# A change to a kernel

A Trainium2 kernel in raw Bass for eight cores. Each change is traced through the code before it is run; then its result is given, and at the end why.

## The inputs

The reference program's inputs, by name, type and shape, before any split over the cores:

~~~text
L0_attn_x: float32 [8, 2048, 1024]
L0_attn_ln_g: float32 [1024]
L0_attn_ln_b: float32 [1024]
L0_attn_Wx: float32 [1024, 1024]
L0_attn_Ww: float32 [1024, 1024]
L0_attn_bw: float32 [1024]
L0_attn_Wk: float32 [1024, 1024]
L0_attn_Wv: float32 [1024, 1024]
L0_attn_Wr: float32 [1024, 1024]
L0_attn_Wo: float32 [1024, 1024]
L0_ffn_ln_gamma: float32 [1024]
L0_ffn_ln_beta: float32 [1024]
L0_ffn_fc1_q: int32 [1024, 4096]
L0_ffn_fc1_scales: float32 [8, 4096]
L0_ffn_fc1_bias: float32 [4096]
L0_ffn_fc2_q: int32 [4096, 1024]
L0_ffn_fc2_scales: float32 [32, 1024]
L0_ffn_fc2_bias: float32 [1024]
~~~

## The kernel

This version passes the check below. Parts that the changes do not touch are left out, as marked.

~~~python
import itertools
import numpy as np
import ml_dtypes
from contextlib import ExitStack
import concourse.bass as bass
import concourse.mybir as mybir
from concourse.bass_utils import run_bass_kernel_spmd
F32 = mybir.dt.float32
F16 = mybir.dt.float16
BF16 = mybir.dt.bfloat16
I32 = mybir.dt.int32
AF = mybir.ActivationFunctionType
ALU = mybir.AluOpType
D = 1024
NH = 16
L = 128
W = 32
NSUB = 4
EPS = 1e-5
KSL = 8
T = 2048
NCH = T // L
KT_OFF = [0, 32, 96, 192]
KT_SZ = [32, 64, 96, 128]
R_C = 320
DEL_C = 448
EPS_C = 449
ES_C = 450
NE = 454
EST = 456
def build_constants():
    ind = np.triu(np.ones((L, L), np.float32))
    zero = np.zeros(L, np.float32)
    U = np.zeros((L, NE), np.float32)
    for i in range(NSUB):
        ref = ind[:, i * W - 1] if i else zero
        for s in range(KT_SZ[i]):
            U[:, KT_OFF[i] + s] = ind[:, s] - ref
        for t in range(i * W, (i + 1) * W):
            U[:, R_C + t] = ref - ind[:, t]
        U[:, ES_C + i] = -ref
    U[:, DEL_C] = -ind[:, 127]
    U[:, EPS_C] = ind[:, 95] - ind[:, 127]
    msk = (np.arange(L)[:, None] <= np.arange(L)[None, :]).astype(np.float32)
    return dict(c_U=U.astype(np.float16), c_MSK=msk.astype(ml_dtypes.bfloat16),
                c_ID=np.eye(128, dtype=np.float32).astype(ml_dtypes.bfloat16))
PRE = [("K", i) for i in range(8)] + [("Z", i) for i in range(4)] + [("R", i) for i in range(4)]
def slot_fill(s):
    p = s // 2 + 1
    blks = [("V", 2 * s), ("V", 2 * s + 1)]
    if s == 0:
        blks += [("R", 4 + j) for j in range(4)]
    if 0 < s and s + 1 < NCH:
        blks += [("Z", 2 * s + 2), ("Z", 2 * s + 3)]
    if 1 < s and p < NCH // 2:
        blks += [("K" if s % 2 == 0 else "R", 4 * p + j) for j in range(4)]
    return [blks[i:i + 1] for i in range(8)]
FILL = [slot_fill(s) for s in range(NCH)]
ORDER = list(PRE)
for _s in range(NCH):
    if _s:
        ORDER += [("O", 2 * _s - 2), ("O", 2 * _s - 1)]
    ORDER += [blk for pt in FILL[_s] for blk in pt]
ORDER += [("O", 2 * NCH - 2), ("O", 2 * NCH - 1)]
BLK_N = {blk: n for n, blk in enumerate(ORDER)}
NPB = 4
NDQ = 48
NQ2E = NDQ - 32
XT = [[s + 4] if s + 4 < NCH else [] for s in range(NCH)]
DQ_N = [0] + [3] * 11 + [4] * 3 + [3]
DQ = [list(range(sum(DQ_N[:s]), sum(DQ_N[:s + 1]))) for s in range(NCH)]
def build():
    nc = bass.Bass("TRN2", target_bir_lowering=False,
                   dynamic_dma_scratch_size=2048)
    ctx = ExitStack()
    def din(name, shape, dt=F32):
        return nc.dram_tensor(name, shape, dt, kind="ExternalInput").ap()
    x = din("x", [T, D])
    gc, bc = din("gc", [128, KSL]), din("bc", [128, KSL])
    g2c, b2c, b1c = din("g2c", [128, KSL]), din("b2c", [128, KSL]), din("b1c", [128, 32])
    bw = din("bw", [D])
    WxT, Ww = din("WxT", [D, D]), din("Ww", [D, D])
    Wk, Wv, Wr, Wo = (din(n, [D, D]) for n in ("Wk", "Wv", "Wr", "Wo"))
    q1, s1 = din("q1", [D, 4096], I32), din("s1", [8, 4096])
    q2, s2, b2f = din("q2", [4096, D], I32), din("s2", [32, D]), din("b2f", [D])
    c_U = din("c_U", [L, NE], F16)
    c_MSK, c_ID = din("c_MSK", [L, 128], BF16), din("c_ID", [128, 128], BF16)
    out = nc.dram_tensor("out", [T, D], F32, kind="ExternalOutput").ap()
    def dram(name, shape, dt):
        return nc.dram_tensor(name, shape, dt, kind="Internal").ap()
    u_d = dram("u_d", [T, D], F32)
    xn2_d = dram("xn2_d", [T, D], BF16)
    w1_d = dram("w1_d", [128, 32 * D], BF16)
    w2_d = dram("w2_d", [128, 32 * D], BF16)
    s1b_d = dram("s1b_d", [8, 4096], BF16)
    s2b_d = dram("s2b_d", [32, D], BF16)
    ARENA = (nc.sbuf_bytes_remaining - 64) & ~31
    arena = nc.alloc_sbuf_tensor("arena", [128, ARENA], mybir.dt.uint8)
    abase = nc.lookup_mloc(arena).addr
    at = [abase]
    def sb(name, shape, dt):
        o = at[0]
        at[0] = (o + int(np.prod(shape[1:])) * mybir.dt.size(dt) + 31) & ~31
        assert at[0] <= abase + ARENA, (name, at[0] - abase)
        return nc.alloc_sbuf_tensor_at(name, shape, dt, offset=o)
    gcol, bcol = sb("gcol", [128, KSL], F32), sb("bcol", [128, KSL], F32)
    g2col, b2col = sb("g2col", [128, KSL], F32), sb("b2col", [128, KSL], F32)
    b1col = sb("b1col", [128, 32], F32)
    m3c = sb("m3c", [128, 4 * NCH], F32)
    bn1, bn2, bn3 = (sb(f"bn{i}", [128, 12], F32) for i in (1, 2, 3))
    mv1 = [sb(f"mv1{i}", [128, 4], F32) for i in range(2)]
    rs1 = [sb(f"rs1{i}", [128, 2], F32) for i in range(2)]
    mv2 = [sb(f"mv2{i}", [128, 4], F32) for i in range(2)]
    mv3 = [sb(f"mv3{i}", [128, 4], F32) for i in range(2)]
    rs2 = [sb(f"rs2{i}", [128, 1], F32) for i in range(2)]
    nm3 = [sb(f"nm3{i}", [128, 1], F32) for i in range(2)]
    bnst = sb("bnst", [128, 2 * 12], F32)
    mv = sb("mv", [128, 2 * 2], F32)
    rs = sb("rs", [128, 2 * 4], F32)
    nhalf = sb("nhalf", [128, 2], F32)
    cU = sb("cU", [128, NE], F16)
    msk = sb("msk", [128, 128], BF16)
    idn = sb("idn", [128, 128], BF16)
    bwrow = sb("bwrow", [128, D + 128], BF16)
    ones = bwrow[0:1, D:D + 128]
    sc2 = sb("sc2", [128, D], BF16)
    wbase = at[0]
    wK, wR, wM, wV = (sb(n, [128, KSL * D], BF16) for n in ("wK", "wR", "wM", "wV"))
    hbase = at[0]
    vtm = [sb(f"vtm{i}", [128, D], BF16) for i in range(2)]
    ebase = at[0]
    Eb = [sb(f"Eb{i}", [128, KSL, EST], BF16) for i in range(2)]
    ktil = sb("ktil", [128, KSL, 320], BF16)
    rtil = sb("rtil", [128, KSL, 128], BF16)
    rt0 = sb("rt0", [128, KSL, 128], BF16)
    pev = [sb(f"pev{i}", [128, D], BF16) for i in range(2)]
    eend = at[0]
    xn_fm = [None] * 3
    xn_fm[1] = sb("xn_fm1", [128, KSL, 256], BF16)
    xbase = at[0]
    xn_fm[2] = sb("xn_fm2", [128, KSL, 256], BF16)
    xn_fm[0] = sb("xn_fm0", [128, KSL, 256], BF16)
    dbase = at[0]
    xb = [sb(f"xb{i}", [128, D], F32) for i in range(2)]
    zs = [sb(f"zs{i}", [128, 512], F32) for i in range(2)]
    rz = [sb(f"rz{i}", [128, 512], F32) for i in range(1)]
    xn_tm = sb("xn_tm", [128, D], BF16)
    kfm = [sb(f"kfm{i}", [128, KSL, 256], BF16) for i in range(2)]
    rfm = [sb(f"rfm{i}", [128, KSL, 256], BF16) for i in range(2)]
    spb = [sb(f"spb{i}", [128, D], F16) for i in range(2)]
    khtm = sb("khtm", [128, D], BF16)
    S = [sb(f"S{i}", [128, 512], BF16) for i in range(2)]
    Sd = sb("Sd", [128, 512], F32)
    Sa = sb("Sa", [128, 512], F32)
    yfm = [sb(f"yfm{i}", [128, D], BF16) for i in range(2)]
    dqw = [sb(f"dqw{i}", [128, D], BF16) for i in range(2)]
    wO = sb("wO", [128, KSL * D], BF16)
    dend = at[0]
    qbase = at[0]
    dqi = [sb(f"dqi{i}", [128, D], I32) for i in range(3)]
    obase = at[0]
    sc1 = sb("sc1", [128, 4 * D], BF16)
    rbase = at[0]
    xr = [sb(f"xr{i}", [128, D], F32) for i in range(3)]
    xn2b = sb("xn2b", [128, D], BF16)
    xn2f = [sb(f"xn2f{i}", [128, D], BF16) for i in range(2)]
    NRA, NRB = 6, 6
    at[0] = ebase
    wsa = [sb(f"wsa{i}", [128, D], F32) for i in range(NRA)]
    assert at[0] <= eend
    at[0] = qbase
    wsb = [sb(f"wsb{i}", [128, D], F32) for i in range(3)]
    at[0] = rbase
    wsb += [sb(f"wsb{i + 3}", [128, D], F32) for i in range(3)]
    xq = [nc.alloc_sbuf_tensor_at(f"xq{i}", [128, D], F32, offset=nc.lookup_mloc(rfm[i]).addr)
          for i in range(2)]
    at[0] = wbase
    fw1 = sb("fw1", [128, 32 * D], BF16)
    assert at[0] == hbase
    fh = sb("fh", [128, 32 * 512], BF16)
    assert at[0] <= xbase
    at[0] = xbase
# ... lines 183 to 198 left out
    up = nc.alloc_psum_tensor("up", [128, 1024], F32).ap()
    op = nc.alloc_psum_tensor("op", [128, 512], F32).ap()
    pb = [nc.alloc_psum_tensor(f"pb{i}", [128, 512], F32).ap() for i in range(NPB)]
    tb = nc.alloc_psum_tensor("tb", [128, 512], F32).ap()
# ... lines 203 to 205 left out
    def sem(name):
        return ctx.enter_context(nc.semaphore(name))
# ... lines 208 to 247 left out
    def x_home(c):
        if c in (2, 3):
            return xq[c - 2], 1, d_xq[c - 2]
        return xb[c % 2], (c // 2 if c >= 4 else 1), d_x[c % 2]
    def sync_prog(e):
        def x_load(c):
            dst, _, done = x_home(c)
            if c >= 4:
                e.wait_ge(s_xn, 1 + (c - 4) if c < 6 else c - 1)
            e.dma_start(out=dst[:, :], in_=x[L * c:L * (c + 1), :]).then_inc(done, 16)
        def wk_load(n):
            if n >= NRA:
                e.wait_ge(s_ck, n - NRA + 1)
            e.dma_start(out=wsa[n % NRA][:, :],
                        in_=Wk[128 * n:128 * (n + 1), :]).then_inc(d_wa[n % NRA], 16)
        def ww_load(n):
            h, j = n // 4, n % 4
            r = 8 + n
            if r - NRA < 8:
                e.wait_ge(s_ck, r - NRA + 1)
            else:
                e.wait_ge(s_cw, r - NRA - 7)
            e.dma_start(out=wsa[r % NRA][:, :].rearrange("q (a f) -> q a f", a=2),
                        in_=Ww[256 * j:256 * (j + 1), 512 * h:512 * (h + 1)].rearrange(
                            "(a q) f -> q a f", q=128)).then_inc(d_wa[r % NRA], 16)
        def wb_load(n):
            if n >= NRB:
                e.wait_ge(s_cp, n - NRB + 1)
            src = (WxT, Wr, Wv, Wo)[n // 8]
            e.dma_start(out=wsb[n % NRB][:, :],
                        in_=src[128 * (n % 8):128 * (n % 8 + 1), :]).then_inc(d_wb[n % NRB], 16)
# ... lines 279 to 348 left out
    def attn_stores(e, c):
        e.wait_ge(s_u, 2 * (c + 1))
        e.dma_start(out=u_d[L * c:L * (c + 1), :], in_=xr[c % 3][:, :]).then_inc(d_u[c % 3], 16)
        e.wait_ge(s_x2f, c + 1)
        e.dma_start(out=xn2_d[L * c:L * (c + 1), :],
                    in_=xn2f[c % 2][:, :]).then_inc(d_n[c % 2], 16)
    def dq_load(e, t):
        if t < 32:
            blk, j = t // 8, t % 8
            src = q1[128 * j:128 * (j + 1), 1024 * blk:1024 * (blk + 1)]
        else:
            src = q2[128 * (t - 32):128 * (t - 31), :]
        e.dma_start(out=dqi[t % 3][:, :], in_=src).then_inc(d_dqi[t % 3], 16)
    def dq_store(e, t):
        dst = w1_d if t < 32 else w2_d
        e.wait_ge(s_dq, t + 1)
        e.dma_start(out=dst[:, D * (t % 32):D * (t % 32 + 1)],
                    in_=dqw[t % 2][:, :]).then_inc(d_dqw[t % 2], 16)
        if t + 3 < NDQ:
            dq_load(e, t + 3)
    def fx_load(e, g):
        for j in range(4):
            c = 4 * g + j
            e.dma_start(out=fxn2[g % 2][:, :].rearrange("q (s t) -> q s t", s=KSL)
                        [:, :, 128 * j:128 * (j + 1)],
                        in_=xn2_d[L * c:L * (c + 1), :].rearrange(
                            "q (s t) -> q s t", s=KSL)).then_inc(d_fx[g % 2][j], 16)
    def w1_load(e, b):
        for t in range(2):
            e.wait_ge(d_dqw[t], 16 * 4 * (b + 1))
        e.dma_start(out=fw1[:, 8192 * b:8192 * (b + 1)],
                    in_=w1_d[:, 8192 * b:8192 * (b + 1)]).then_inc(d_w1[b], 16)
    def q2_load(e, m):
        e.dma_start(out=q2i[m % NQ2][:, :],
                    in_=q2[128 * (NQ2E + m):128 * (NQ2E + m + 1), :]).then_inc(d_q2[m % NQ2], 16)
    def u_load(e, c):
        e.dma_start(out=fu[c % 3][:, :],
                    in_=u_d[L * c:L * (c + 1), :]).then_inc(d_mi[c % 3], 16)
    def sync_ffn(e):
# ... lines 388 to 409 left out
        for b in range(3):
            e.wait_ge(d_u[b], 16 * (6 if b == 0 else 5))
        for b in range(2):
            e.wait_ge(d_n[b], 16 * 8)
# ... lines 414 to 431 left out
    def tensor_prog(e):
# ... lines 433 to 448 left out
        tensor_xT(e, 3)
        for blk in PRE[4:8]:
            tensor_block(e, blk)
        for k in range(KSL):
            e.wait_ge(s_cp, k + 1)
# ... lines 454 to 473 left out
        e.wait_ge(s_Mev, 16)
        for blk in PRE[8:]:
            tensor_block(e, blk)
        for s in range(NCH):
            tensor_slot(e, s)
        tensor_ffn(e)
    def tensor_xT(e, c):
        e.wait_ge(s_xn, c + 1)
        if 0 < c < 5:
            e.wait_ge(s_xnf, c)
        if c >= 5:
            e.wait_ge(s_S, c - 4)
        for k in range(KSL):
            ins = e.transpose(tbb[:, 128 * k:128 * (k + 1)], xn_tm[:, 128 * k:128 * (k + 1)],
                              idn[:, :])
        ins.then_inc(s_tx, 1)
    def tensor_block(e, blk):
        kd, idx = blk
        n = BLK_N[blk]
        bank = pb[n % NPB]
        if n >= NPB:
            pk, pi = ORDER[n - NPB]
            e.wait_ge(s_free[pk], pi + 1)
        if kd == "O":
            c, h = idx // 2, idx % 2
            e.wait_ge(s_y, 2 * c + 2)
            if idx == 0:
                e.wait_ge(s_cp, 26)
                e.wait_ge(s_co, 6)
            for k in range(KSL):
                ins = e.matmul(bank, yfm[c % 2][:, 128 * k:128 * (k + 1)],
                               wO[:, D * k + 512 * h:D * k + 512 * (h + 1)], start=(k == 0),
                               stop=(k == KSL - 1), skip_group_check=True)
        elif kd in "ZV":
            c, h = idx // 2, idx % 2
            w = wM if kd == "Z" else wV
            e.wait_ge(s_xnf, c + 1)
            if kd == "Z" and idx == 0:
                e.wait_ge(s_bw, 2)
            if kd == "V" and idx == 0:
                e.wait_ge(s_cp, 24)
            xs = xn_fm[(c // 2) % 3]
            t0 = 128 * (c % 2)
            for k in range(KSL):
                ins = e.matmul(bank, xs[:, k, t0:t0 + 128],
                               w[:, D * k + 512 * h:D * k + 512 * (h + 1)], start=(k == 0),
                               stop=(k == KSL - 1 and kd == "V"), skip_group_check=True)
            if kd == "Z":
                ins = e.matmul(bank, ones, bwrow[0:1, 512 * h:512 * (h + 1)], start=False,
                               stop=True, skip_group_check=True)
        else:
            p, m = idx // 4, idx % 4
            w = wK if kd == "K" else wR
            e.wait_ge(s_xnf, 2 * p + 2)
            if kd == "R" and idx == 0:
                e.wait_ge(s_cp, 16)
            for q in range(2):
                f0 = 128 * (2 * m + q)
                for k in range(KSL):
                    ins = e.matmul(bank[:, 256 * q:256 * (q + 1)], w[:, D * k + f0:D * k + f0 + 128],
                                   xn_fm[p % 3][:, k, :], start=(k == 0), stop=(k == KSL - 1),
                                   skip_group_check=True)
        ins.then_inc(s_mm[kd], 1)
    def tensor_E(e, c, sl):
        if sl < 2:
            if c:
                e.wait_ge(s_pe, 2 * c)
        else:
            e.wait_ge(s_E, 8 * c + sl - 1)
        e.wait_ge(s_sp, 2 * c + 1 + sl // 4)
        e.matmul(up[:, 512 * (sl % 2):512 * (sl % 2) + NE], spb[c % 2][:, 128 * sl:128 * (sl + 1)],
                 cU[:, :], start=True, stop=True, skip_group_check=True).then_inc(s_Emm, 1)
    def tensor_P(e, c, hh):
        e.wait_ge(s_kt, 8 * c + 4 * (hh + 1))
        e.wait_ge(s_rt, 2 * c + hh + 1)
        if hh:
            e.wait_ge(s_pe, 2 * c + 1)
        else:
            e.wait_ge(s_E, 8 * c + 8)
        for i in range(NSUB):
            sr = KT_SZ[i]
            for q in range(4):
                sl = 4 * hh + q
                for u in range(2):
                    ins = e.matmul(up[0:sr, 512 * u + 128 * q + 32 * i:512 * u + 128 * q + 32 * i + 32],
                                   ktil[64 * u:64 * u + 64, sl, KT_OFF[i]:KT_OFF[i] + sr],
                                   rtil[64 * u:64 * u + 64, sl, 32 * i:32 * i + 32],
                                   start=True, stop=True, skip_group_check=True)
        ins.then_inc(s_P, 1)
    def tensor_PV(e, c, hh):
        e.wait_ge(s_r0, 2 * c + hh + 1)
        if c or hh:
            e.wait_ge(s_y, 2 * c + hh)
        if c:
            e.wait_ge(s_S, c)
        e.wait_ge(s_v, 2 * c + 2)
        for q in range(4):
            sl = 4 * hh + q
            for u in range(2):
                e.matmul(op[64 * u:64 * u + 64, 128 * q:128 * (q + 1)],
                         S[c % 2][64 * u:64 * u + 64, 64 * sl:64 * (sl + 1)],
                         rt0[64 * u:64 * u + 64, sl, :], start=(q == 0), stop=False,
                         skip_group_check=True)
        e.wait_ge(s_pe, 2 * c + hh + 1)
        for q in range(4):
            sl = 4 * hh + q
            for u in range(2):
                h = 2 * sl + u
                ins = e.matmul(op[64 * u:64 * u + 64, 128 * q:128 * (q + 1)],
                               vtm[c % 2][:, 64 * h:64 * (h + 1)],
                               pev[hh][:, 512 * u + 128 * q:512 * u + 128 * (q + 1)],
                               start=False, stop=(q == 3), skip_group_check=True)
        ins.then_inc(s_PV, 1)
    def tensor_kT(e, c):
        if c:
            e.wait_ge(s_x2f, c)
        elif XT[c]:
            e.wait_ge(s_xnf, XT[c][0] + 1)
        for k in range(KSL):
            ins = e.transpose(tbb[:, 128 * k:128 * (k + 1)], ktil[:, k, 192:320], idn[:, :])
        ins.then_inc(s_tk, 1)
    def tensor_sadd(e, c):
        e.wait_ge(s_kh, c + 1)
        for h in range(NH):
            ins = e.matmul(tb[64 * (h % 2):64 * (h % 2) + 64, 64 * (h // 2):64 * (h // 2) + 64],
                           khtm[:, 64 * h:64 * (h + 1)], vtm[c % 2][:, 64 * h:64 * (h + 1)],
                           start=True, stop=True, skip_group_check=True)
        ins.then_inc(s_sa, 1)
    def tensor_x2T(e, c):
        e.wait_ge(s_x2, c + 1)
        if c == NCH - 1:
            e.wait_ge(s_x2f, c)
        elif XT[c + 1]:
            e.wait_ge(s_xnf, XT[c + 1][0] + 1)
        else:
            e.wait_ge(s_S, c + 1)
        for k in range(KSL):
            ins = e.transpose(tbb[:, 128 * k:128 * (k + 1)], xn2b[:, 128 * k:128 * (k + 1)],
                              idn[:, :])
        ins.then_inc(s_tx2, 1)
    def tensor_slot(e, s):
        def fill(i):
            for blk in FILL[s][i]:
                tensor_block(e, blk)
        tensor_E(e, s, 0)
        tensor_E(e, s, 1)
        if s:
            tensor_block(e, ("O", 2 * s - 2))
            tensor_block(e, ("O", 2 * s - 1))
        tensor_E(e, s, 2)
        tensor_E(e, s, 3)
        fill(0)
        tensor_E(e, s, 4)
        tensor_E(e, s, 5)
        fill(1)
        tensor_E(e, s, 6)
        tensor_E(e, s, 7)
        fill(2)
        for c in XT[s]:
            tensor_xT(e, c)
        fill(3)
        tensor_P(e, s, 0)
        fill(4)
        tensor_PV(e, s, 0)
        tensor_P(e, s, 1)
        if s:
            tensor_x2T(e, s - 1)
        fill(5)
        tensor_PV(e, s, 1)
        if s + 1 < NCH:
            tensor_kT(e, s)
        fill(6)
        if s + 1 < NCH:
            tensor_sadd(e, s)
        fill(7)
    def tensor_ffn(e):
        e.wait_ge(s_pe, 2 * NCH)
        for g in range(4):
            fx = fxn2[g % 2]
            for n in range(32):
                N = 32 * g + n
                if N == 2:
                    tensor_block(e, ("O", 2 * NCH - 2))
                    tensor_block(e, ("O", 2 * NCH - 1))
                    e.wait_ge(s_y, 2 * NCH)
                if N == 12:
                    tensor_x2T(e, NCH - 1)
                if N >= 3:
                    e.wait_ge(s_silu, N - 2)
                if g == 0 and n % 8 == 0:
                    e.wait_ge(d_w1[n // 8], 16)
                for k in range(KSL):
                    if n == 0:
                        e.wait_ge(s_fx, KSL * g + k + 1)
                    c0 = 8192 * (n // 8) + 1024 * k + 128 * (n % 8)
                    ins = e.matmul(f1b[N % 3], fw1[:, c0:c0 + 128],
                                   fx[:, 512 * k:512 * (k + 1)], start=(k == 0),
                                   stop=(k == KSL - 1), skip_group_check=True)
                ins.then_inc(s_f1, 1)
            if g == 0:
                e.wait_ge(s_v, 2 * NCH)
                e.wait_ge(s_u, 2 * NCH)
            for j in range(4):
                for hf in range(2):
                    i = 2 * (4 * g + j) + hf
                    if i >= 4:
                        e.wait_ge(s_t, i - 3)
                    for k in range(32):
                        if j == 0 and hf == 0:
                            e.wait_ge(s_silu, 32 * g + k + 1)
                        if i == 0 and k < NQ2E and k % 4 == 0:
                            e.wait_ge(d_w2[k // 4], 16)
                        if i == 0 and k >= NQ2E:
                            e.wait_ge(s_dq, NDQ + k - NQ2E + 1)
                        ins = e.matmul(pb[i % 4], fh[:, 512 * k + 128 * j:512 * k + 128 * (j + 1)],
                                       fw2[:, D * k + 512 * hf:D * k + 512 * (hf + 1)],
                                       start=(k == 0), stop=(k == 31), skip_group_check=True)
                    ins.then_inc(s_f2, 1)
    def vector_prog(e):
        e.memset(ones, 1.0).then_inc(s_init, 1)
        e.memset(nhalf[:, :], -0.5).then_inc(s_init, 1)
        e.memset(S[0][:, :], 0.0).then_inc(s_init, 1)
        vector_ln1(e, 0)
        for c in range(3):
            vector_ln1(e, c + 1)
            vector_xnf(e, c)
        vector_xnf(e, 3)
        e.wait_ge(d_bw, 32)
        for h in range(2):
            e.tensor_copy(out=bwrow[0:1, 512 * h:512 * (h + 1)],
                          in_=zs[h][0:1, :]).then_inc(s_bw, 1)
        for n in range(8):
            h, j = n // 4, n % 4
            r = 8 + n
            e.wait_ge(d_wa[r % NRA], 16 * (r // NRA + 1))
            e.tensor_copy(out=wV[:, 2 * D * j:2 * D * (j + 1)].rearrange("q (a f) -> q a f", a=2)
                          [:, :, 512 * h:512 * (h + 1)],
                          in_=wsa[r % NRA][:, :].rearrange("q (a f) -> q a f", a=2)).then_inc(s_cw, 1)
        vector_ln1(e, 4)
        for blk in PRE:
            vector_block(e, blk)
        for s in range(NCH):
            vector_slot(e, s)
        vector_ln2(e, NCH - 1)
        vector_u(e, NCH - 1)
        for m in range(4):
            vector_dequant2(e, m)
        vector_x2f(e, NCH - 1)
        for m in range(4, 32 - NQ2E):
            vector_dequant2(e, m)
        vector_ffn(e)
    def vector_ln1(e, c):
        m = mv1[c % 2]
        xt, n, landed = x_home(c)
        e.wait_ge(landed, 16 * n)
        for h in range(2):
            e.bn_stats(out=bn1[:, 6 * h:6 * h + 6],
                       in_=xt[:, 512 * h:512 * (h + 1)]).then_inc(s_b1, 1)
        e.wait_ge(s_b1, 3 * c + 2)
        if c >= 2:
            e.wait_ge(s_p1, 2 * (c - 1))
        e.bn_aggr(out=m[:, 0:2], in_=bn1[:, :]).then_inc(s_b1, 1)
        e.wait_ge(s_b1, 3 * c + 3)
        e.tensor_scalar(out=m[:, 2:3], in0=m[:, 1:2], scalar1=(1.0 + EPS), scalar2=EPS * EPS,
                        op0=ALU.mult, op1=ALU.add).then_inc(s_v1, 1)
    def vector_xnf(e, c):
        p = c // 2
        t0 = 128 * (c % 2)
        e.wait_ge(s_tx, c + 1)
# ... lines 743 to 750 left out
        ins.then_inc(s_xnf, 1)
    def vector_block(e, blk):
        kd, idx = blk
        bank = pb[BLK_N[blk] % NPB]
        c, h = idx // 2, idx % 2
        if kd == "Z":
            e.wait_ge(s_zl, idx + 1)
            if c >= 2:
                e.wait_ge(s_Emm, 8 * (c - 1))
            e.scalar_tensor_tensor(out=spb[c % 2][:, 512 * h:512 * (h + 1)], in0=bank, scalar=0.0,
                                   in1=zs[idx % 2][:, :], op0=ALU.max,
                                   op1=ALU.add).then_inc(s_sp, 1)
    def vector_kt(e, c, hh):
        p, t0 = c // 2, 128 * (c % 2)
        a, b = 4 * hh, 4 * hh + 4
        Ec = Eb[c % 2]
        e.wait_ge(s_E, 8 * c + b)
        e.wait_ge(s_k, 4 * p + 2 * (hh + 1))
        e.wait_ge(s_r, 4 * p + 2 * (hh + 1))
        if c:
            e.wait_ge(s_P, 2 * c - 1 + hh)
            if hh == 0:
                e.wait_ge(s_tk, c)
                e.wait_ge(s_r0, 2 * c)
        for i in range(NSUB):
            e.tensor_mul(out=ktil[:, a:b, KT_OFF[i]:KT_OFF[i] + KT_SZ[i]],
                         in0=kfm[p % 2][:, a:b, t0:t0 + KT_SZ[i]],
                         in1=Ec[:, a:b, KT_OFF[i]:KT_OFF[i] + KT_SZ[i]]).then_inc(s_kt, 1)
        e.tensor_mul(out=rtil[:, a:b, :], in0=rfm[p % 2][:, a:b, t0:t0 + 128],
                     in1=Ec[:, a:b, R_C:R_C + 128]).then_inc(s_rt, 1)
    def vector_pe(e, c, hh):
        e.wait_ge(s_P, 2 * c + hh + 1)
        if c:
            e.wait_ge(s_PV, 2 * c - 1 + hh)
        e.tensor_tensor(out=pev[hh][:, :].rearrange("q (n t) -> q n t", t=128),
                        in0=up.rearrange("q (n t) -> q n t", t=128),
                        in1=msk[:, :].unsqueeze(1).broadcast_to([128, 8, 128]),
                        op=ALU.mult).then_inc(s_pe, 1)
    def vector_state(e, c):
        e.wait_ge(s_sa, c + 1)
        e.tensor_tensor(out=Sa[:, :].rearrange("q (s n) -> q s n", n=64),
                        in0=tb.rearrange("q (s n) -> q s n", n=64),
                        in1=Eb[c % 2][:, :, EPS_C:EPS_C + 1].broadcast_to([128, KSL, 64]),
                        op=ALU.mult).then_inc(s_Sa, 1)
        e.wait_ge(s_Sa, c + 1)
        e.wait_ge(s_Sd, c + 1)
        if c:
            e.wait_ge(s_PV, 2 * c)
        e.tensor_add(out=S[(c + 1) % 2][:, :], in0=Sd[:, :], in1=Sa[:, :]).then_inc(s_S, 1)
    def vector_ln2(e, c):
        m = mv2[c % 2]
        for h in range(2):
            e.wait_ge(s_mm["O"], 2 * c + h + 1)
            e.bn_stats(out=bn2[:, 6 * h:6 * h + 6],
                       in_=pb[BLK_N[("O", 2 * c + h)] % NPB]).then_inc(s_b2, 1)
        e.wait_ge(s_b2, 3 * c + 2)
        if c >= 2:
            e.wait_ge(s_p2, 2 * (c - 1))
        e.bn_aggr(out=m[:, 0:2], in_=bn2[:, :]).then_inc(s_b2, 1)
        e.wait_ge(s_b2, 3 * c + 3)
        e.tensor_scalar_add(out=m[:, 2:3], in0=m[:, 1:2], scalar1=EPS).then_inc(s_v2, 1)
    def vector_u(e, c):
        xu = xr[c % 3]
        e.wait_ge(s_p2, 2 * c + 1)
        e.wait_ge(d_xr[c % 3], 16 * (c // 3 + 1))
        for h in range(2):
            e.scalar_tensor_tensor(out=xu[:, 512 * h:512 * (h + 1)],
                                   in0=pb[BLK_N[("O", 2 * c + h)] % NPB], scalar=rs2[c % 2][:, 0:1],
                                   in1=xu[:, 512 * h:512 * (h + 1)], op0=ALU.mult,
                                   op1=ALU.add).then_inc(s_u, 1)
            e.wait_ge(s_u, 2 * c + h + 1)
            e.bn_stats(out=bn3[:, 6 * h:6 * h + 6],
                       in_=xu[:, 512 * h:512 * (h + 1)]).then_inc(s_b3, 1)
        m = mv3[c % 2]
        e.wait_ge(s_b3, 3 * c + 2)
        if c >= 2:
            e.wait_ge(s_p3, 3 * (c - 1))
        e.bn_aggr(out=m[:, 0:2], in_=bn3[:, :]).then_inc(s_b3, 1)
        e.wait_ge(s_b3, 3 * c + 3)
        e.tensor_scalar_add(out=m[:, 2:3], in0=m[:, 1:2], scalar1=EPS).then_inc(s_v3, 1)
        e.tensor_scalar(out=m[:, 3:4], in0=m[:, 1:2], scalar1=(1.0 + EPS), scalar2=EPS * EPS,
                        op0=ALU.mult, op1=ALU.add).then_inc(s_v3, 1)
    def vector_x2f(e, c):
        e.wait_ge(s_tx2, c + 1)
        if c >= 2:
            e.wait_ge(d_n[c % 2], 16 * (c // 2))
        e.tensor_copy(out=xn2f[c % 2][:, :], in_=tbb[:, :]).then_inc(s_x2f, 1)
    def vector_dequant(e, t):
        b = t % 2
        if t == 0:
            e.wait_ge(d_sc, 32)
        e.wait_ge(d_dqi[t % 3], 16 * (t // 3 + 1))
        if t >= 2:
            e.wait_ge(d_dqw[b], 16 * (t // 2))
        scl = sc1[:, D * (t // 8):D * (t // 8 + 1)] if t < 32 else sc2[:, :]
        e.scalar_tensor_tensor(out=dqw[b][:, :], in0=dqi[t % 3][:, :], scalar=-128.0, op0=ALU.add,
                               in1=scl, op1=ALU.mult).then_inc(s_dq, 1)
    def vector_dequant2(e, m):
        k = NQ2E + m
        e.wait_ge(d_q2[m % NQ2], 16 * (m // NQ2 + 1))
        if m == 0:
            e.wait_ge(s_mm["O"], 2 * NCH)
            for b in range(2):
                e.wait_ge(d_dqw[b], 16 * NDQ // 2)
        e.scalar_tensor_tensor(out=fw2[:, D * k:D * (k + 1)], in0=q2i[m % NQ2][:, :],
                               scalar=-128.0, op0=ALU.add, in1=sc2[:, :],
                               op1=ALU.mult).then_inc(s_dq, 1)
    def vector_slot(e, s):
        dq = iter(DQ[s])
        def fill(i):
            for blk in FILL[s][i]:
                vector_block(e, blk)
        def dequant(n=1):
            for t in itertools.islice(dq, n):
                vector_dequant(e, t)
        def wo_cast(a, b):
            for k in range(a, b):
                r = 24 + k
                e.wait_ge(d_wb[r % NRB], 16 * (r // NRB + 1))
                e.tensor_copy(out=wO[:, D * k:D * (k + 1)], in_=wsb[r % NRB][:, :]).then_inc(s_co, 1)
        if 0 < s and s + 4 < NCH:
            vector_ln1(e, s + 4)
        if s:
            vector_ln2(e, s - 1)
        vector_kt(e, s, 0)
        if s:
            vector_u(e, s - 1)
        vector_kt(e, s, 1)
        dequant()
        if s == 0:
            e.wait_ge(s_Mmm, 16)
            wo_cast(2, 5)
        fill(2)
        for c in XT[s]:
            vector_xnf(e, c)
        vector_pe(e, s, 0)
        fill(3)
        if s:
            vector_x2f(e, s - 1)
        vector_pe(e, s, 1)
        if s == 0:
            wo_cast(5, 8)
        dequant(3)
        if s + 1 < NCH:
            vector_state(e, s)
        if s == 15:
            vector_fx(e, 0)
    def vector_fx(e, g):
        for j in range(4):
            e.wait_ge(d_fx[g % 2][j], 16 * (g // 2 + 1))
        for k in range(KSL):
            sl = fxn2[g % 2][:, 512 * k:512 * (k + 1)]
            e.tensor_scalar(out=sl, in0=sl, scalar1=g2col[:, k:k + 1], scalar2=b2col[:, k:k + 1],
                            op0=ALU.mult, op1=ALU.add).then_inc(s_fx, 1)
    def vector_ffn(e):
        e.wait_ge(d_b2, 16)
        e.tensor_scalar_mul(out=b2h[:, :], in0=b2h[:, :], scalar1=0.5).then_inc(s_b2h, 1)
        for c in range(NCH):
            b, q = c % 2, c % 3
            e.wait_ge(s_xp, 2 * (c + 1))
            for hf in range(2):
                i = 2 * c + hf
                tl = ft[b][:, 512 * hf:512 * (hf + 1)]
                e.wait_ge(s_f2, i + 1)
                e.scalar_tensor_tensor(out=tl, in0=pb[i % 4], scalar=0.5, op0=ALU.mult,
                                       in1=tl, op1=ALU.add).then_inc(s_t, 1)
                e.wait_ge(s_t, i + 1)
                if c >= 2 and hf == 0:
                    e.wait_ge(s_mv, c - 1)
                e.bn_stats(out=bnst[:, 12 * b + 6 * hf:12 * b + 6 * hf + 6],
                           in_=tl).then_inc(s_bn, 1)
            e.wait_ge(s_bn, 2 * (c + 1))
            if c >= 2:
                e.wait_ge(s_rs, 4 * (c - 1))
            e.bn_aggr(out=mv[:, 2 * b:2 * b + 2],
                      in_=bnst[:, 12 * b:12 * (b + 1)]).then_inc(s_mv, 1)
            if c % 4 == 0 and c // 4 + 1 < 4:
                vector_fx(e, c // 4 + 1)
            e.wait_ge(s_id, c + 1)
            e.wait_ge(d_mi[q], 16 * (c // 3 + 1))
            e.tensor_add(out=fo[b][:, :], in0=fo[b][:, :], in1=fu[q][:, :]).then_inc(s_out, 1)
    def scalar_prog(e):
        for n in range(8):
            e.wait_ge(d_wa[n % NRA], 16 * (n // NRA + 1))
            e.activation(out=wK[:, D * n:D * (n + 1)], in_=wsa[n % NRA][:, :],
                         func=AF.Identity).then_inc(s_ck, 1)
        for blk in PRE[:8]:
            scalar_block(e, blk)
        for m in range(16):
            i, h = m % 8, m // 8
            e.wait_ge(s_Mmm, m + 1)
            e.activation(out=wM[:, D * i + 512 * h:D * i + 512 * (h + 1)], in_=mbanks[m % 8],
                         func=AF.Identity).then_inc(s_Mev, 1)
        for blk in PRE[8:]:
            scalar_block(e, blk)
        for s in range(NCH):
            scalar_slot(e, s)
        scalar_ffn(e)
    def scalar_block(e, blk):
        kd, idx = blk
        bank = pb[BLK_N[blk] % NPB]
        if kd == "Z":
            z = zs[idx % 2]
            e.wait_ge(s_mm["Z"], idx + 1)
            if idx >= 2:
                e.wait_ge(s_sp, idx - 1)
            e.activation(out=z[:, :], in_=bank, func=AF.Abs).then_inc(s_za, 1)
            e.wait_ge(s_za, idx + 1)
            e.activation(out=z[:, :], in_=z[:, :], func=AF.Exp, scale=-1.0).then_inc(s_ze, 1)
            e.wait_ge(s_ze, idx + 1)
            e.activation(out=z[:, :], in_=z[:, :], func=AF.Ln, bias=1.0).then_inc(s_zl, 1)
        elif kd == "K":
            p, m = idx // 4, idx % 4
            e.wait_ge(s_mm["K"], idx + 1)
            if p >= 2:
                e.wait_ge(s_kt, 8 * 2 * (p - 1))
            e.activation(out=kfm[p % 2][:, 2 * m:2 * m + 2, :].rearrange("q s t -> q (s t)"),
                         in_=bank, func=AF.Identity).then_inc(s_k, 1)
        elif kd == "V":
            c, h = idx // 2, idx % 2
            e.wait_ge(s_mm["V"], idx + 1)
            if c >= 2:
                e.wait_ge(s_sa, c - 1)
            e.activation(out=vtm[c % 2][:, 512 * h:512 * (h + 1)], in_=bank,
                         func=AF.Identity).then_inc(s_v, 1)
        elif kd == "R":
            p, m = idx // 4, idx % 4
            e.wait_ge(s_mm["R"], idx + 1)
            if idx:
                e.wait_ge(s_r, idx)
            e.activation(out=rz[0][:, :], in_=bank, func=AF.Exp, scale=-1.0).then_inc(s_re, 1)
            e.wait_ge(s_re, idx + 1)
            e.activation(out=rz[0][:, :], in_=rz[0][:, :], func=AF.Ln, bias=1.0).then_inc(s_rl, 1)
            e.wait_ge(s_rl, idx + 1)
            if p >= 2:
                e.wait_ge(s_rt, 2 * 2 * (p - 1))
            e.activation(out=rfm[p % 2][:, 2 * m:2 * m + 2, :].rearrange("q s t -> q (s t)"),
                         in_=rz[0][:, :], func=AF.Exp, scale=-1.0).then_inc(s_r, 1)
    def scalar_E(e, c, sl):
        e.wait_ge(s_Emm, 8 * c + sl + 1)
        if c >= 2 and sl == 0:
            e.wait_ge(s_S, c - 1)
            e.wait_ge(s_kt, 8 * (c - 1))
            e.wait_ge(s_rt, 2 * (c - 1))
            e.wait_ge(s_r0, 2 * (c - 1))
        e.activation(out=Eb[c % 2][:, sl, 0:NE],
                     in_=up[:, 512 * (sl % 2):512 * (sl % 2) + NE], func=AF.Exp).then_inc(s_E, 1)
    def scalar_y(e, c, hh):
        e.wait_ge(s_PV, 2 * c + hh + 1)
        if c >= 2:
            e.wait_ge(s_mm["O"], 2 * (c - 1))
        e.activation(out=yfm[c % 2][:, 512 * hh:512 * (hh + 1)], in_=op,
                     func=AF.Identity).then_inc(s_y, 1)
    def scalar_x2(e, c):
        e.wait_ge(s_p3, 3 * (c + 1))
        e.wait_ge(s_u, 2 * (c + 1))
        if c:
            e.wait_ge(s_tx2, c)
        e.activation(out=xn2b[:, :].rearrange("q (j k r) -> q k j r", j=8, k=8),
                     in_=xr[c % 3][:, :].rearrange("q (k j r) -> q k j r", j=8, k=8),
                     func=AF.Identity, scale=m3c[:, 4 * c + 1:4 * c + 2], bias=nm3[c % 2][:, 0:1]).then_inc(s_x2, 1)
    def scalar_slot(e, s):
        def fill(i):
            for blk in FILL[s][i]:
                scalar_block(e, blk)
        for sl in range(4):
            scalar_E(e, s, sl)
        fill(0)
        scalar_E(e, s, 4)
        scalar_E(e, s, 5)
        fill(1)
        scalar_E(e, s, 6)
        scalar_E(e, s, 7)
        fill(2)
        if s:
            scalar_x2(e, s - 1)
        fill(3)
        fill(4)
        scalar_y(e, s, 0)
        fill(5)
        scalar_y(e, s, 1)
        if s + 1 < NCH:
            e.wait_ge(s_tk, s + 1)
            e.activation(out=khtm[:, :], in_=tbb[:, :], func=AF.Identity).then_inc(s_kh, 1)
        fill(6)
        fill(7)
    def scalar_ffn(e):
        for g in range(4):
            for n in range(32):
                e.wait_ge(s_f1, 32 * g + n + 1)
                if n == 0 and g:
                    e.wait_ge(s_f2, 8 * g)
                if n == 0 and g == 0:
                    e.wait_ge(s_PV, 2 * NCH)
                    e.wait_ge(s_r0, 2 * NCH)
                if n == 9 and g == 0:
                    scalar_x2(e, NCH - 1)
                e.activation(out=fh[:, 512 * n:512 * (n + 1)],
                             in_=f1b[(32 * g + n) % 3], func=AF.Silu,
                             bias=b1col[:, n:n + 1]).then_inc(s_silu, 1)
                if n == 4 and g:
                    scalar_out(e, 4 * g - 1)
            for j in range(3):
                scalar_out(e, 4 * g + j)
        scalar_out(e, NCH - 1)
    def scalar_out(e, c):
        b = c % 2
        e.wait_ge(s_rs, 4 * (c + 1))
        if c >= 2:
            e.wait_ge(d_o[b], 16 * (c // 2))
        e.activation(out=fo[b][:, :], in_=ft[b][:, :], func=AF.Identity,
                     scale=rs[:, 4 * b + 1:4 * b + 2],
                     bias=rs[:, 4 * b + 3:4 * b + 4]).then_inc(s_id, 1)
    def gpsimd_prog(e):
        e.dma_start(out=s1b_d, in_=s1).then_inc(d_scl, 16)
        e.dma_start(out=s2b_d, in_=s2).then_inc(d_scl, 16)
        e.wait_ge(s_init, 3)
        for c in range(4):
            gpsimd_xn(e, c)
        for n in range(26):
            dst = (wO, wR, wV, wO)[n // 8]
            k = n % 8
            if n == 16:
                e.wait_ge(s_Mmm, 16)
                gpsimd_xn(e, 4)
            e.wait_ge(d_wb[n % NRB], 16 * (n // NRB + 1))
            e.tensor_copy(out=dst[:, D * k:D * (k + 1)],
                          in_=wsb[n % NRB][:, :]).then_inc(s_cp, 1)
        for s in range(NCH):
            if 0 < s and s + 4 < NCH:
                gpsimd_xn(e, s + 4)
            if s:
                gpsimd_ln2(e, s - 1)
            gpsimd_r0(e, s, 0)
            if s:
                gpsimd_ln3(e, s - 1)
            gpsimd_r0(e, s, 1)
            if s + 1 < NCH:
                e.wait_ge(s_S, s)
                if s:
                    e.wait_ge(s_E, 8 * s + 8)
                e.tensor_tensor(out=Sd[:, :].rearrange("q (s n) -> q s n", n=64),
                                in0=S[s % 2][:, :].rearrange("q (s n) -> q s n", n=64),
                                in1=Eb[s % 2][:, :, DEL_C:DEL_C + 1].broadcast_to([128, KSL, 64]),
                                op=ALU.mult).then_inc(s_Sd, 1)
        gpsimd_ln2(e, NCH - 1)
        gpsimd_ln3(e, NCH - 1)
        gpsimd_ffn(e)
    def gpsimd_xn(e, c):
        m, r = mv1[c % 2], rs1[c % 2]
        e.wait_ge(s_v1, c + 1)
        e.tensor_tensor(out=r[:, 0:1], in0=m[:, 2:3], in1=nhalf[:, 0:1],
                        op=ALU.pow).then_inc(s_p1, 1)
        e.wait_ge(s_p1, 2 * c + 1)
        e.tensor_scalar(out=r[:, 1:2], in0=m[:, 0:1], scalar1=r[:, 0:1], scalar2=-1.0,
                        op0=ALU.mult, op1=ALU.mult).then_inc(s_p1, 1)
        e.wait_ge(s_p1, 2 * c + 2)
        if c:
            e.wait_ge(s_tx, c)
        e.tensor_scalar(out=xn_tm[:, :], in0=x_home(c)[0][:, :], scalar1=r[:, 0:1],
                        scalar2=r[:, 1:2], op0=ALU.mult, op1=ALU.add).then_inc(s_xn, 1)
    def gpsimd_r0(e, c, hh):
        a, b = 4 * hh, 4 * hh + 4
        e.wait_ge(s_rt, 2 * c + hh + 1)
        if c:
            e.wait_ge(s_PV, 2 * c - 1 + hh)
        e.tensor_tensor(out=rt0[:, a:b, :].rearrange("q s (i t) -> q s i t", t=32),
                        in0=rtil[:, a:b, :].rearrange("q s (i t) -> q s i t", t=32),
                        in1=Eb[c % 2][:, a:b, ES_C:ES_C + 4].unsqueeze(3).broadcast_to(
                            [128, 4, 4, 32]), op=ALU.mult).then_inc(s_r0, 1)
    def gpsimd_ln2(e, c):
        m = mv2[c % 2]
        e.wait_ge(s_v2, c + 1)
        if c >= 2:
            e.wait_ge(s_u, 2 * (c - 1))
        e.tensor_tensor(out=rs2[c % 2][:, :], in0=m[:, 2:3], in1=nhalf[:, 0:1],
                        op=ALU.pow).then_inc(s_p2, 1)
        e.wait_ge(s_p2, 2 * c + 1)
        e.tensor_scalar(out=m3c[:, 4 * c + 3:4 * c + 4], in0=m[:, 0:1], scalar1=rs2[c % 2][:, 0:1],
                        scalar2=-1.0, op0=ALU.mult, op1=ALU.mult).then_inc(s_p2, 1)
    def gpsimd_ln3(e, c):
        m = mv3[c % 2]
        e.wait_ge(s_v3, 2 * c + 2)
        e.tensor_tensor(out=m3c[:, 4 * c:4 * c + 2], in0=m[:, 2:4], in1=nhalf[:, 0:2],
                        op=ALU.pow).then_inc(s_p3, 1)
        e.wait_ge(s_p3, 3 * c + 1)
# ... lines 1137 to 1166 left out
    def gpsimd_pre(e, c):
        b, q = c % 2, c % 3
        e.wait_ge(d_mi[q], 16 * (c // 3 + 1))
        if c >= 2:
            e.wait_ge(s_id, c - 1)
        e.tensor_scalar(out=ft[b][:, :], in0=fu[q][:, :],
                        scalar1=m3c[:, 4 * c:4 * c + 1], scalar2=m3c[:, 4 * c + 2:4 * c + 3],
                        op0=ALU.mult, op1=ALU.add).then_inc(s_xp, 1)
        e.wait_ge(s_xp, 2 * c + 1)
        e.tensor_add(out=ft[b][:, :], in0=ft[b][:, :], in1=b2h[:, :]).then_inc(s_xp, 1)
# ... lines 1177 to 1183 left out
def by_group(v):
    v = np.reshape(v, (8, 8, 16)).transpose(1, 0, 2)
    return np.ascontiguousarray(np.reshape(v, (KSL, 128)).T)
def hidden(a):
    lead = np.shape(a)[:-1]
    a = np.reshape(a, lead + (32, 32, 4))
    return np.ascontiguousarray(np.swapaxes(a, -3, -2)).reshape(lead + (4096,))
# ... lines 1191 to 1219 left out
~~~

## The check

Each version is built for the chip and then run in the instruction-level simulator with its race detector on. The run must end, and the outputs must be finite and agree with the reference within bounds. A version can fail by a data race, a semaphore race, a deadlock, NaN or inf, wrong values, a read of memory that it has not written, or a refusal by the build. The simulator fills memory that was never written with NaN and refuses most reads of bytes that still belong to an earlier tile.

## Change 1, to the kernel above

~~~diff
--- before.py
+++ after.py
@@ -44,22 +44,23 @@
     msk = (np.arange(L)[:, None] <= np.arange(L)[None, :]).astype(np.float32)
     return dict(c_U=U.astype(np.float16), c_MSK=msk.astype(ml_dtypes.bfloat16),
                 c_ID=np.eye(128, dtype=np.float32).astype(ml_dtypes.bfloat16))
-PRE = [("K", i) for i in range(8)] + [("Z", i) for i in range(4)] + [("R", i) for i in range(4)]
+PRE = [("K", i) for i in range(8)] + [("Z", i) for i in range(2)] + [("R", i) for i in range(4)]
 def slot_fill(s):
     p = s // 2 + 1
-    blks = [("V", 2 * s), ("V", 2 * s + 1)]
     if s == 0:
-        blks += [("R", 4 + j) for j in range(4)]
+        blks = [("Z", 2), ("Z", 3), ("V", 0), ("V", 1), ("R", 6), ("R", 7)]
+    else:
+        blks = [("V", 2 * s), ("V", 2 * s + 1)]
     if 0 < s and s + 1 < NCH:
         blks += [("Z", 2 * s + 2), ("Z", 2 * s + 3)]
     if 1 < s and p < NCH // 2:
         blks += [("K" if s % 2 == 0 else "R", 4 * p + j) for j in range(4)]
     return [blks[i:i + 1] for i in range(8)]
 FILL = [slot_fill(s) for s in range(NCH)]
+LEAD = [[("O", 2 * s - 2), ("O", 2 * s - 1)] if s else [("R", 4), ("R", 5)] for s in range(NCH)]
 ORDER = list(PRE)
 for _s in range(NCH):
-    if _s:
-        ORDER += [("O", 2 * _s - 2), ("O", 2 * _s - 1)]
+    ORDER += LEAD[_s]
     ORDER += [blk for pt in FILL[_s] for blk in pt]
 ORDER += [("O", 2 * NCH - 2), ("O", 2 * NCH - 1)]
 BLK_N = {blk: n for n, blk in enumerate(ORDER)}
@@ -617,9 +618,8 @@
                 tensor_block(e, blk)
         tensor_E(e, s, 0)
         tensor_E(e, s, 1)
-        if s:
-            tensor_block(e, ("O", 2 * s - 2))
-            tensor_block(e, ("O", 2 * s - 1))
+        for blk in LEAD[s]:
+            tensor_block(e, blk)
         tensor_E(e, s, 2)
         tensor_E(e, s, 3)
         fill(0)
@@ -875,6 +875,9 @@
         vector_kt(e, s, 0)
         if s:
             vector_u(e, s - 1)
+        else:
+            fill(0)
+            fill(1)
         vector_kt(e, s, 1)
         dequant()
         if s == 0:
@@ -1013,7 +1016,11 @@
         def fill(i):
             for blk in FILL[s][i]:
                 scalar_block(e, blk)
-        for sl in range(4):
+        for sl in range(2):
+            scalar_E(e, s, sl)
+        for blk in LEAD[s]:
+            scalar_block(e, blk)
+        for sl in range(2, 4):
             scalar_E(e, s, sl)
         fill(0)
         scalar_E(e, s, 4)
~~~

### Trace

**1. The diff, hunk by hunk.**
- Hunk 1, `PRE`: drops Z2 and Z3, so the list has 14 blocks instead of 16.
- Hunk 1, `slot_fill(0)`: becomes Z2, Z3, V0, V1, R6, R7. Other slots are unchanged.
- Hunk 1, `LEAD`/`ORDER`: a list of lead blocks per slot, R4 and R5 for slot 0 and the two O blocks otherwise. This renumbers `BLK_N`, and with it the `pb` bank of each early block.
- Hunk 2, `tensor_slot`: issues `LEAD[s]` between E1 and E2, for slot 0 as well.
- Hunk 3, `vector_slot`: for s = 0 adds `fill(0)` and `fill(1)` between the two `vector_kt` calls. Touches `spb[1]`, `zs`, `s_zl`, `s_sp`.
- Hunk 4, `scalar_slot`: E0, E1, the lead blocks, then E2, E3. Touches `rz`, `rfm[1]`, `s_re`, `s_rl`, `s_r`.

**2. Numbering and banks.** The new order is K0–K7 at n = 0–7, Z0 and Z1 at 8, 9, R0–R3 at 10–13, R4 and R5 at 14, 15, Z2 and Z3 at 16, 17, V0 and V1 at 18, 19, R6 and R7 at 20, 21. O0 and O1 are at 22, 23. Before, PRE held 16 and slot 0 held 6; now 14 and 8. Both give 22, so every block from O0 on, to the last O31, keeps its number and bank.

**3. Does every engine walk each block exactly once, in an order its counters accept?**
- Tensor: Z0, Z1, R0–R3 in `PRE[8:]`, then E0, E1, R4, R5, E2, E3, Z2, E4, E5, Z3, E6, E7, V0, xT(4), V1, P0, R6, PV0, P1, R7, PV1.
- Scalar: the same block order, since `fill(0)` to `fill(7)` are all called and LEAD was added.
- Vector handles only kind Z in `vector_block`: Z0, Z1 from PRE, Z2, Z3 from the new `fill(0)`, `fill(1)`. Its later `fill(2)`, `fill(3)` meet V0 and V1 in slot 0, which do nothing there. In slot 1 index 2 and 3 are Z4 and Z5, as before.
- `scalar_block` has no branch for O, so LEAD in later slots adds nothing.

Within each kind the index rises by one, so `s_mm[kd] >= idx + 1`, `s_zl >= idx + 1` and `s_r >= idx` still name the right increment. The slices `PRE[4:8]` and `PRE[:8]` still hold K blocks only.

**4. Bank reuse.** `e.wait_ge(s_free[pk], pi + 1)` uses ORDER[n-4]. The definition of `s_free` is left out, but the kinds K, Z, R, V, O are the same.
- R0 (n = 10, bank 2) waits K6; R1 waits K7; R2 (n = 12, bank 0) waits Z0; R3 waits Z1.
- R4 (14) waits R0; R5 waits R1; Z2 (16) waits R2; Z3 waits R3.
- V0 (18) waits R4; V1 waits R5; R6 (20) waits Z2; R7 waits Z3; O0 (22) waits V0; O1 waits V1; V2 (24) waits R6.

The M product also uses banks between K and Z, but `e.wait_ge(s_Mev, 16)` stands before `PRE[8:]`. The formula derives from the new ORDER, and the issue order in step 3 matches that ORDER, so reuse is guarded.

**5. Can E for chunk 0 run with only Z0 and Z1 done?** `e.wait_ge(s_sp, 2 * c + 1 + sl // 4)` asks 1 for sl 0–3 and 2 for sl 4–7. Z0 fills columns 0–511 of `spb[0]`, Z1 the rest. Both come from PRE. For chunk 1 the waits are 3 and 4, met by Z2 and Z3 in slot 0. `spb[1]` has no earlier reader, so the missing `s_Emm` wait at c = 1 is harmless. Closed.

**6. `zs` and `rz` reuse.** Scalar Z2 waits `s_sp >= 1` before overwriting `zs[0]`, Z3 waits 2; both counts come from PRE. Z4 waits 3, from Vector's Z2. R4 waits `s_r >= 4` before writing `rz[0]`, R5 waits 5. The chained Abs, Exp, Ln keep their own waits `s_za` and `s_ze`, which the Trainium skill's VectorE page on same-engine reads shows to be needed for scalar results as well.

**7. R4 earlier: does it overwrite a live `xq[1]`?** `xq` lies on `rfm`, and `rfm[1]` is first written by R4's last Exp. R4's matmul waits `s_xnf >= 4`, which follows `s_tx >= 4`, hence `s_xn >= 4`, hence `gpsimd_xn(3)` has read `xq[1]`. Vector's bn_stats of it also precedes via `s_v1`. The readers of `rfm[1]` start at c = 2 with `s_r >= 6`. Weight `wR` is complete from R0's `s_cp >= 16`. Closed.

**8. Z2 and Z3 later: are operands still alive?** They read `xn_fm[0]`, `wM` and `bwrow`. `xn_fm[0]` is rewritten for chunk 6 in slot 2. The guarding lines of `vector_xnf` are left out, but V2 and V3 read the same buffer in slot 1, after Z3 on the tensor queue. The Trainium skill's TensorE page states that matmuls complete in program order, so a guard that covers V3 covers Z3. `wM` is replaced only by the FFN's `fw1`.

**9. Deadlock hunt in slot 0.**
- Vector: `kt(0,0)` needs `s_E >= 4`, `s_k >= 2`, `s_r >= 2`. Scalar reaches E3 after R4 and R5, whose matmuls need only R0 and R1 freed. Tensor E2 needs `s_E >= 1`, E3 needs 2, both from before.
- Vector Z2 needs `s_zl >= 3`. Scalar does Z2 right after E3, needing `s_mm["Z"] >= 3`, and tensor Z2 needs R2 freed. No Vector result of slot 0 is needed.
- Vector Z3 needs `s_zl >= 4`. Scalar does it after E5; tensor E5 needs `s_E >= 4` and `s_sp >= 2`. Met.
- `kt(0,1)` needs `s_E >= 8`. Scalar goes on to E7 without Vector. Met.
- Tensor V0 needs `s_cp >= 24` from GpSimd, which needs `s_Mmm >= 16`, xn(4) with `s_v1 >= 5` from Vector before PRE, and loads. No cycle.
- Tensor P0 needs `s_kt >= 4`, `s_rt >= 1`, `s_E >= 8`. R6 then needs Z2 freed, which Vector does before `kt(0,1)`. PV0 needs `s_v >= 2`, which scalar gives in `fill(2)` and `fill(3)`, ahead of `scalar_y`. P1 needs `s_pe >= 1`, from `vector_pe(0,0)`, which waits `s_P >= 1` from before R6.
- R7 needs Z3 freed, already past. `vector_xnf(4)` needs `s_tx >= 5`: xT(4) follows V0 and has no wait on it.

The chain runs through to `vector_state(0)`.

**10. Middle and last slots.** At s = 7 LEAD is O12, O13, at the same point between E1 and E2 as before; scalar runs E0–E3 with no-ops between. At s = 15 LEAD is O28, O29. The tail O30, O31 stays in `tensor_ffn` with the same banks. The left-out parts of `sync_prog` and `sync_ffn` wait on counters whose totals are unchanged.

**11. Semaphore and bank collisions.** `s_sp` is still raised only by Vector, `s_r` only by Scalar. While Vector reads the Z2 bank 0, Scalar reads `up` or bank 1, and tensor may write only banks released by step 4. Abs and the Vector read of one bank are ordered by `s_zl`. New instructions are the old ones moved, with legal engines and operands.

**12. Weighing.** The riskiest new access is R6's write to bank 0 over Z2, now read late in slot 0 by Vector; the `s_free` wait on Z2 closes it, and step 9 shows that the wait is met. No printed line leaves a fault, so the forecast is a pass.

Verdict before the run: it passes the check (chance of passing: 92 in 100).

### Result

The version passed the check.

## Why change 1 passed

A near version deadlocked:

~~~text
DeadlockException: Deadlock detected!
simulate(): machine quiescent with 5 timeline(s) still parked — deadlock:
  Core 0: DVE waits for PE, PE waits for DVE.
  Core 0: DVE is stuck at I-8375 (EventSemaphore, just before kernel.py:785): s_P (Sem153) is 1 and must be >= 2. PE I-1316 (Matmult, kernel.py:559) would add 1, but comes 71 instructions after I-1245, where PE is stuck; 30 more instructions would add to it.
  Core 0: PE is stuck at I-1245 (EventSemaphore, just before kernel.py:534): s_sp (Sem142) is 2 and must be >= 3. DVE I-8442 (TensorScalarPtr, kernel.py:760) would add 1, but comes 67 instructions after I-8375, where DVE is stuck; 27 more instructions would add to it.
[cut]
~~~

From that version to this one:

~~~diff
--- before.py
+++ after.py
@@ -876,4 +876,7 @@
         if s:
             vector_u(e, s - 1)
+        else:
+            fill(0)
+            fill(1)
         vector_kt(e, s, 1)
         dequant()
~~~

The weak point is the release of Z2's bank. In the new order Z2 is block 16 and R6 is block 20, both on `pb[0]`. Before R6, the wait `e.wait_ge(s_free[pk], pi + 1)` therefore asks for the third Z release. That release is the `s_sp` increment in `vector_block`, as the near run shows by naming `s_sp` "must be >= 3".

Z2 and Z3 left PRE for slot 0's first two fill places, which the old `vector_slot` never walks: it calls only `fill(2)` and `fill(3)`. The added `else:` branch with `fill(0)` and `fill(1)` makes Vector issue both before `vector_kt(e, s, 1)`.

Without it, `s_sp` stops at 2 from Z0 and Z1. The Tensor engine then parks before R6's first matmul, after P(0,0) and before P(0,1): `s_P` is 1, and of what the Tensor engine issues between these two (R6 and PV(0,0)) only R6 waits for a Z release. Vector waits for `s_P` 2 in `vector_pe(0, 1)`, so the two block each other. The next `s_sp` increment that Vector holds is slot 1's Z4: Z4 to Z31 are 28 blocks, matching the one named plus "27 more".

The rule comes from the code and the message: a wait is met only if the awaited engine issues the increment ahead of its own dependent wait.

The trace in hindsight. The forecast was right. Step 9 decided it: it notes that R6 "needs Z2 freed, which Vector does before `kt(0,1)`", the very link whose absence deadlocked the near version. Steps 2 and 4 supplied the numbers, and they recount: Z2 at 16, R6 at 20, O0 still at 22. Two sentences are too broad, without effect on the verdict. Step 1 says that the bank of each early block changes, but K0 to K7, Z0, Z1, R6 and R7 keep their number and bank, and R4 and R5 keep their banks. Step 11 limits Scalar to `up` or bank 1 while Vector reads Z2's bank 0, but no wait stops Scalar from going on to V0 and V1 in banks 2 and 3; these are still not bank 0.

Some support lies in left-out lines: `s_free` and the `M` banks in steps 4 and 11, the guard in `vector_xnf` in step 8, the FFN reload of `wM` in step 8, and the counters in step 10. The pass settles these for the simulator only; a run on a chip is not run.

To carry over. When blocks move between a shared prologue and per-slot fill lists, check for every engine that its slot program walks the new list positions, and that each bank-release increment is issued before that engine's next wait on work behind the release.
